# A change to a kernel

A Trainium2 kernel in Tile for eight cores. Each change is traced through the code before it is run; then its result is given, and at the end why.

## The inputs

From the reference program:

~~~python
kernel_name = 'mk_prb_d1_jaxref_r8_add70f'
~~~

The reference program's inputs, by name, type and shape, before any split over the cores:

~~~text
L0_attn_hidden_states: bfloat16 [4, 1024, 128]
L0_attn_W_q: bfloat16 [128, 128]
L0_attn_W_k: bfloat16 [128, 128]
L0_attn_W_v: bfloat16 [128, 128]
L0_attn_W_b: bfloat16 [128, 4]
L0_attn_conv_w_q: bfloat16 [128, 4]
L0_attn_conv_w_k: bfloat16 [128, 4]
L0_attn_conv_w_v: bfloat16 [128, 4]
L0_attn_fir_short_w: bfloat16 [4, 32, 3]
L0_attn_fir_long_w: bfloat16 [4, 32, 31]
L0_attn_W_fuse1: bfloat16 [512, 256]
L0_attn_b_fuse1: bfloat16 [256]
L0_attn_W_fuse2: bfloat16 [256, 16]
L0_attn_b_fuse2: bfloat16 [16]
L0_attn_others_log_tau: bfloat16 [4]
L0_attn_norm_w: bfloat16 [32]
L0_attn_W_o: bfloat16 [128, 128]
L0_ffn_Wgate: bfloat16 [128, 8]
L0_ffn_bgate: bfloat16 [8]
L0_ffn_W1: bfloat16 [8, 128, 256]
L0_ffn_b1: bfloat16 [8, 256]
L0_ffn_W2: bfloat16 [8, 128, 256]
L0_ffn_b2: bfloat16 [8, 256]
L0_ffn_Wg: bfloat16 [8, 256, 256]
L0_ffn_bg: bfloat16 [8, 256]
L0_ffn_Wl: bfloat16 [8, 256, 256]
L0_ffn_bl: bfloat16 [8, 256]
L0_ffn_W3: bfloat16 [8, 256, 128]
L0_ffn_b3: bfloat16 [8, 128]
~~~

## The kernel

This version passes the check below.

~~~python
import numpy as np
import ml_dtypes
import concourse.bass as bass
import concourse.tile as tile
from concourse import mybir
from concourse.libnrt import PhysicalAddress
from concourse.replica_groups import get_dma_mask_from_physical, logical_to_physical_core_id
BF = mybir.dt.bfloat16
F32 = mybir.dt.float32
ALU = mybir.AluOpType
AF = mybir.ActivationFunctionType
AX = mybir.AxisListType
POOL = mybir.EngineType.Pool
X = "L0_attn_hidden_states"
LEVELS = (2, 4, 8, 16, 32)
DIAG = 4096.0
HALO = 64
N = 512
def input_shard_spec():
    return {X: (("core_a", "core_b"), "hbm", None)}
def _consts():
    i = np.arange(128)
    r, c = i[:, None], i[None, :]
    blocks = {}
    blocks["ident"] = (r == c) * 1.0
    low = (r == c + 1) & (c % 2 == 0)
    blocks["m2l"] = low * 1.0 + (r == c) / DIAG
    blocks["m2u"] = low.T * 1.0 + (r == c) / DIAG
    blocks["dneg"] = (r == c) * -DIAG
    for b in LEVELS[:4]:
        same = (r // (2 * b)) == (c // (2 * b))
        blocks["mu%d" % b] = (same & ((r // b) % 2 == 0) & ((c // b) % 2 == 1)) * 1.0
    blocks["mA"] = (c >= r) * 1.0
    hb = (r // 32) == (c // 32)
    blocks["bo"] = hb * 1.0
    blocks["bo32"] = hb / 32.0
    blocks["rep"] = (r % 32 == c % 32) * 1.0
    blocks["ones"] = np.ones((128, 128))
    blocks["zero"] = np.zeros((128, 128))
    names = list(blocks)
    arr = np.concatenate([blocks[n] for n in names], axis=1).astype(ml_dtypes.bfloat16)
    return names, np.ascontiguousarray(arr)
def _route(arm, rank):
    me = int(arm) % 128
    base = arm.logical - arm.logical % 8
    phys = logical_to_physical_core_id(base + rank, arm.node_id_4)
    pa = PhysicalAddress.from_phys(phys, node_id=arm.node_id_4)
    return dict(pid=pa.pnc, routing_id=pa.rid, dma_engine_mask=get_dma_mask_from_physical(me, phys))
def kernel(tc, ins, outs):
    nc = tc.nc
    V, S, G, PE, SP = nc.vector, nc.scalar, nc.gpsimd, nc.tensor, nc.sync
    I = {k[3:]: v for k, v in ins.items()}
    x = ins[X]
    out = outs[0]
    names, arr = _consts()
    NCONST = arr.shape[1]
    cdram = nc.inline_tensor(arr, name="kconsts")
    from contextlib import ExitStack
    es = ExitStack()
    with es:
        cp = es.enter_context(tc.tile_pool(name="cp", bufs=1))
        wp = es.enter_context(tc.tile_pool(name="wp", bufs=2))
        psA = es.enter_context(tc.tile_pool(name="psA", bufs=4, space=bass.MemoryType.PSUM))
        psF = es.enter_context(tc.tile_pool(name="psF", bufs=3, space=bass.MemoryType.PSUM))
        psO = es.enter_context(tc.tile_pool(name="psO", bufs=1, space=bass.MemoryType.PSUM))
        dp = es.enter_context(tc.tile_pool(name="dp", bufs=1, space=bass.MemoryType.DRAM))
        def ct(name, shape, dt=BF):
            return cp.tile(shape, dt, name=name)
        def pa(dt=F32):
            return psA.tile([128, 512], dt, name="pa", tag="pa")
        def py_():
            return pa()[:, 0:256]
        def pf(dt=F32):
            return psF.tile([128, 512], dt, name="pf", tag="pf")
        x_h = ct("x_h", [HALO, 128])
        x_snd = ct("x_snd", [HALO, 128])
        recvS = ct("recvS", [128, 128])
        recv = ct("recv", [128, 8, 512])
        out_sb = ct("out_sb", [128, 4, 128])
        x_tm = ct("x_tm", [128, 4, 128])
        SP.dma_start(out=x_tm[:], in_=x[0].rearrange("(p t) d -> p t d", t=4))
        S.dma_start(out=x_snd[:], in_=x[0, 512 - HALO:512, :])
        ltau = ct("ltau", [128, 4])
        S.dma_start(out=ltau[:], in_=I["attn_others_log_tau"][:].partition_broadcast(128))
        wz = ct("wz", [128, 512])
        V.memset(wz[:].bitcast(F32), 0.0)
        G.memset(x_h[:].bitcast(F32), 0.0)
        G.memset(recvS[:].bitcast(F32), 0.0)
        G.memset(recv[:, 0:3].bitcast(F32), 0.0)
        V.memset(recv[:, 3:8].bitcast(F32), 0.0)
        ccm = es.enter_context(tc.collective(replica_groups=[list(range(8))], shared_outs=[x_h[:], recvS[:], recv[:]], sems=4))
        semH, semS, semO0, semO1 = ccm.sems
        S.preload_act_table_set("natural_log_exp_and_others")
        po = psO.tile([128, 512], F32, name="po", tag="po")
        for i in range(10):
            PE.matmul(po[:], lhsT=wz[:, 0:128], rhs=wz[:], start=True, stop=True)
        epsb = ct("epsb", [128, 4], F32)
        for i, v in enumerate((1e-5, 2e-6, 1e-6, 0.0)):
            V.memset(epsb[:, i:i + 1], v)
        def rsqrt(dst, src, ei, tmp):
            n = src.shape[0]
            S.activation(tmp, src, AF.Ln, bias=epsb[0:n, ei:ei + 1])
            return S.activation(dst, tmp, AF.Exp, scale=-0.5)
        cb = ct("cb", [128, NCONST])
        idt = ct("idt", [128, 128])
        SP.dma_start(out=idt[:], in_=cdram[:, 0:128])
        C = {n: cb[:, i * 128:(i + 1) * 128] for i, n in enumerate(names)}
        ident = idt[:]
        C["ident"] = ident
        wqkv = ct("wqkv", [128, 3, 128])
        cw = ct("cw", [128, 3, 512])
        ld = ((0, "attn_W_q", "attn_conv_w_q"), (1, "attn_W_k", "attn_conv_w_k"), (2, "attn_W_v", "attn_conv_w_v"))
        for i, w, c in (ld[1], ld[0], ld[2]):
            SP.dma_start(out=wqkv[:, i, :], in_=I[w][:, :])
            SP.dma_start(out=cw[:, i, :], in_=I[c][:, :].rearrange("c j -> (c j)").partition_broadcast(128))
            if i == 1:
                SP.dma_start(out=cb[:], in_=cdram[:, :])
        wb = ct("wb", [128, 4])
        SP.dma_start(out=wb[:], in_=I["attn_W_b"][:, :])
        wgate = ct("wgate", [128, 8])
        SP.dma_start(out=wgate[:], in_=I["ffn_Wgate"][:, :])
        bgate = ct("bgate", [128, 8])
        SP.dma_start(out=bgate[:], in_=I["ffn_bgate"][:].partition_broadcast(128))
        fsw = ct("fsw", [128, 3])
        flw = ct("flw", [128, 31])
        SP.dma_start(out=fsw[:], in_=I["attn_fir_short_w"][:, :, :].rearrange("h c j -> (h c) j"))
        SP.dma_start(out=flw[:], in_=I["attn_fir_long_w"][:, :, :].rearrange("h c j -> (h c) j"))
        W1 = ct("W1", [128, 8, 256])
        W2 = ct("W2", [128, 8, 256])
        Wg = ct("Wg", [128, 8, 2, 256])
        Wl = ct("Wl", [128, 8, 2, 256])
        W3 = ct("W3", [128, 8, 2, 128])
        b3 = ct("b3", [8, 128])
        wf1 = ct("wf1", [128, 4, 256])
        wf2 = ct("wf2", [128, 2, 16])
        bf2 = ct("bf2", [128, 16])
        nw = ct("nw", [128, 1])
        wo = ct("wo", [128, 128])
        brow = ct("brow", [66, 128])
        def load_ffn(lo, hi):
            SP.dma_start(out=W1[:, lo:hi], in_=I["ffn_W1"][lo:hi].rearrange("e h f -> h e f"))
            SP.dma_start(out=W2[:, lo:hi], in_=I["ffn_W2"][lo:hi].rearrange("e h f -> h e f"))
            for Wt, n in ((Wg, "Wg"), (Wl, "Wl"), (W3, "W3")):
                SP.dma_start(out=Wt[:, lo:hi].rearrange("h e k f -> h (e k) f"), in_=I["ffn_" + n][lo:hi].rearrange("e (k h) f -> h (e k) f", h=128))
        for i, n in enumerate(("b1", "b2", "bg", "bl")):
            SP.dma_start(out=brow[16 * i:16 * i + 16, :], in_=I["ffn_" + n][:, :].rearrange("e (k f) -> (e k) f", f=128))
        SP.dma_start(out=brow[64:66, :], in_=I["attn_b_fuse1"][:].rearrange("(k f) -> k f", f=128))
        load_ffn(0, 2)
        SP.dma_start(out=wf1[:], in_=I["attn_W_fuse1"][:, :].rearrange("(k p) f -> p k f", p=128))
        SP.dma_start(out=wf2[:], in_=I["attn_W_fuse2"][:, :].rearrange("(k p) f -> p k f", p=128))
        SP.dma_start(out=bf2[:], in_=I["attn_b_fuse2"][:].partition_broadcast(128))
        load_ffn(2, 5)
        for h in range(4):
            SP.dma_start(out=nw[32 * h:32 * h + 32, :], in_=I["attn_norm_w"][:].rearrange("(c o) -> c o", o=1))
        SP.dma_start(out=wo[:], in_=I["attn_W_o"][:, :])
        SP.dma_start(out=b3[:], in_=I["ffn_b3"][:, :])
        load_ffn(5, 8)
        for arm in tc.SwitchCoreId([POOL], n=128):
            rank = arm.logical % 8
            if rank % 2 == 0:
                ccm.remote_dma(x_h[:], x_snd[:], remote_sem=semH, **_route(arm, rank + 1))
            else:
                src = logical_to_physical_core_id(arm.logical - 1, arm.node_id_4)
                ne = bin(get_dma_mask_from_physical(src, int(arm) % 128)).count("1")
                ccm.wait_inc(semH, ne, acquire=[x_h[:]])
        hp = tc.high_priority(offset=1000000)
        hp.__enter__()
        st = ct("st", [128, 5, 6], F32)
        mv = ct("mv", [128, 5, 2], F32)
        rstd = ct("rstd", [128, 5], F32)
        for t in range(4):
            V.bn_stats(st[:, t], x_tm[:, t, :])
            V.bn_aggr(mv[:, t], st[:, t])
        lnv = ct("lnv", [128, 5], F32)
        lexp = rsqrt(rstd[:, 0:4], mv[:, 0:4, 1], 0, lnv[:, 0:4])
        xn = ct("xn", [128, 5, 128])
        for t in range(4):
            V.tensor_scalar(xn[:, t], x_tm[:, t, :], mv[:, t, 0:1], rstd[:, t:t + 1], ALU.subtract, ALU.mult)
        wf = ct("wf", [128, 3, 4, 128])
        for i in (1, 0, 2):
            G.tensor_mul(wf[:, i], wqkv[:, i, :].unsqueeze(1).to_broadcast([128, 4, 128]),
                         cw[:, i, :].rearrange("p (c j) -> p j c", j=4))
        xnT = ct("xnT", [128, HALO + N])
        xT = ct("xT", [128, N])
        px = pf(BF)
        for t in range(4):
            PE.transpose(px[:, t * 128:(t + 1) * 128], x_tm[:, t], ident)
        with tc.issue_after(lexp.ins):
            S.copy(xT[:].rearrange("d (p t) -> d t p", t=4), px[:].rearrange("d (t p) -> d t p", t=4))
        pn = pa(BF)
        for t in range(4):
            PE.transpose(pn[:, t * 128:(t + 1) * 128], xn[:, t], ident)
        xd = xnT[:, HALO:].rearrange("d (p t) -> d t p", t=4)
        V.tensor_copy(xd[:, 0:2], pn[:, 0:256].rearrange("d (t p) -> d t p", t=2))
        S.copy(xd[:, 2:4], pn[:, 256:512].rearrange("d (t p) -> d t p", t=2))
        for i in range(1):
            PE.matmul(po[:], lhsT=xn[:, 3], rhs=wz[:], start=True, stop=True)
        hst = V.bn_stats(st[0:HALO, 4], x_h[:])
        V.bn_aggr(mv[0:HALO, 4], st[0:HALO, 4])
        hexp = rsqrt(rstd[0:HALO, 4:5], mv[0:HALO, 4:5, 1], 0, lnv[0:HALO, 4:5])
        itau = ct("itau", [128, 4], F32)
        with tc.issue_after(hexp.ins):
            iexp = S.activation(itau[:], ltau[:], AF.Exp, scale=-1.0)
        with tc.issue_after(iexp.ins):
            spre = S.preload_act_table_set("silu_and_others")
        V.tensor_scalar(xn[0:HALO, 4], x_h[:], mv[0:HALO, 4, 0:1], rstd[0:HALO, 4:5], ALU.subtract, ALU.mult)
        xo = xnT[:, HALO:]
        kT = ct("kT", [128, N])
        qT = ct("qT", [128, N])
        VW = 32 + N + 4
        vT = ct("vT", [128, VW])
        def proj_main(i, mk):
            p = mk()
            for j in (3, 2, 1, 0):
                PE.matmul(p[:, 3 - j:], lhsT=wf[:, i, j], rhs=xnT[:, HALO:HALO - 3 + j + N], start=(j == 3), stop=False, skip_group_check=True)
            return p
        def proj_tail(i, p, dst):
            for j in (2, 1, 0):
                PE.matmul(p[:, 0:3 - j], lhsT=wf[:, i, j], rhs=xnT[:, HALO - 3 + j:HALO], start=False, stop=(j == 0), skip_group_check=True)
            return S.activation(dst, p[:], AF.Silu)
        pk = proj_main(1, pa)
        ph = pa(BF)
        PE.transpose(ph[:, 0:HALO], xn[0:HALO, 4], ident[0:HALO, 0:HALO])
        hcp = V.tensor_copy(xnT[:, 0:HALO], ph[:, 0:HALO])
        pq = proj_main(0, pa)
        proj_tail(1, pk, kT[:])
        proj_tail(0, pq, qT[:])
        PE.matmul(po[:], lhsT=C["zero"], rhs=xo, start=True, stop=False, skip_group_check=True)
        def tok(ap, t):
            return ap.rearrange("c (p t) -> c t p", t=4)[:, t, :]
        with tc.issue_after(hcp.ins):
            ftap = ct("ftap", [128, 34])
            V.tensor_copy(ftap[:, 0:31], flw[:])
            V.tensor_copy(ftap[:, 31:34], fsw[:])
            wcol = ct("wcol", [128, 4, 9])
            V.memset(wcol[:], 0.0)
            p = pa()
            ftm = ct("ftm", [128, 4, 34])
            V.tensor_mul(ftm[:], ftap[:].unsqueeze(1).to_broadcast([128, 4, 34]),
                         C["bo"].rearrange("p (h c) -> p h c", c=32)[:, :, 0:1].to_broadcast([128, 4, 34]))
            PE.matmul(p[:, 0:136], lhsT=C["rep"], rhs=ftm[:].rearrange("p h j -> p (h j)"), start=True, stop=True)
            pw = p[:, 0:136].rearrange("p (h j) -> p h j", h=4)
            for k in range(4):
                ks = slice(32 * k, 32 * k + 32)
                n = 8 if k < 3 else 7
                V.tensor_copy(wcol[ks, :, 0:n], pw[ks, :, k:k + 4 * n - 3:4])
                if k < 3:
                    V.tensor_copy(wcol[ks, :, 8:9], pw[ks, :, 31 + k:32 + k])
            wfir = ct("wfir", [128, 36, 32])
            G.tensor_mul(wfir[:], C["rep"][:, 0:32].unsqueeze(1).to_broadcast([128, 36, 32]),
                         wcol[:].rearrange("p h g -> p (h g)").unsqueeze(2).to_broadcast([128, 36, 32]))
        with tc.issue_after(hcp.ins):
            p = pf()
            for t in range(4):
                PE.matmul(p[:, t * 8:(t + 1) * 8], lhsT=tok(xT[:], t), rhs=wgate[:], start=True, stop=True)
            p2 = pf()
            PE.matmul(p2[:, 0:8], lhsT=C["ones"], rhs=wgate[:], start=True, stop=True)
            csg = ct("csg", [128, 8], F32)
            V.tensor_copy(csg[:], p2[:, 0:8])
            bgf = ct("bgf", [128, 8], F32)
            V.tensor_copy(bgf[:], bgate[:])
            gt = ct("gt", [128, 4, 8], F32)
            V.tensor_mul(gt[:], csg[:].unsqueeze(1).to_broadcast([128, 4, 8]), mv[:, 0:4, 0:1].to_broadcast([128, 4, 8]))
            V.tensor_tensor(gt[:], p[:, 0:32].rearrange("p (t e) -> p t e", t=4), gt[:], ALU.subtract)
        def halves(ap, b, which):
            return ap.rearrange("p t (n two b) -> p t n two b", two=2, b=b)[:, :, :, which, :]
        Uo = ct("Uo", [128, 4, 4, 4, 128])
        Yb = ct("Yb", [128, 5, 4, 4, 128])
        def zero_half(ap, b, which):
            f = ap.rearrange("p h t j -> p (h t) j").bitcast(F32)
            return G.memset(halves(f, b // 2, which), 0.0)
        zer = []
        for li, b in enumerate(LEVELS):
            if li < 4:
                zer.append(zero_half(Uo[:, li], b, 0))
                zer.append(zero_half(Yb[:, li], b, 1))
            else:
                zer.append(G.memset(Yb[:, li].bitcast(F32), 0.0))
        for z in zer:
            tc.add_manual_dep(z.ins, hst.ins.name, mybir.DependencyInfo(mybir.DependencyClass.Sync, mybir.DependencyReason.DATA))
        sqk = ct("sqk", [128, N])
        sqq = ct("sqq", [128, N])
        kp = ct("kp", [128, N])
        qn = ct("qn", [128, N])
        I32 = mybir.dt.int32
        def newton(dst, ms, w, nm):
            ni = ct(nm + "i", [128, w], I32)
            ny = ct(nm + "y", [128, w], I32)
            na = ct(nm + "a", [128, w], F32)
            nb = ct(nm + "b", [128, w], F32)
            V.tensor_single_scalar(ni[:], ms.bitcast(I32), 1, ALU.logical_shift_right)
            V.tensor_scalar(ny[:], ni[:], -1.0, 1597463007.0, ALU.mult, ALU.add)
            yc = ny[:].bitcast(F32)
            for k in range(2):
                V.tensor_mul(na[:], yc, yc)
                V.scalar_tensor_tensor(nb[:], na[:], -0.5, ms, ALU.mult, ALU.mult)
                V.scalar_tensor_tensor(dst if k == 1 else yc, nb[:], 1.5, yc, ALU.add, ALU.mult)
        boc = C["bo"].rearrange("p (h c) -> p h c", c=32)[:, :, 0]
        ms = ct("ms", [128, 48], F32)
        th = ct("thb", [128, 16], F32)
        ib = ct("ib", [128, 16], F32)
        pb = pa()
        for t in range(4):
            PE.matmul(pb[:, 4 * t:4 * t + 4], lhsT=xo[:, 128 * t:128 * t + 128], rhs=wb[:], start=True, stop=True)
        with tc.issue_after(spre.ins):
            S.activation(th[:], pb[:, 0:16], AF.Tanh, scale=0.5)
        V.tensor_scalar(th[:], th[:], 0.5, 0.5, ALU.mult, ALU.add)
        V.tensor_scalar(ms[:, 32:48], th[:], 1e-18, None, ALU.max)
        V.reciprocal(ib[:], ms[:, 32:48])
        V.tensor_mul(sqk[:], kT[:], kT[:])
        V.tensor_mul(sqq[:], qT[:], qT[:])
        V.memset(vT[:, 32 + N:], 0.0)
        pv0 = proj_main(2, pf)
        vsilu = proj_tail(2, pv0, vT[:, 32:32 + N])
        p = pf()
        for j in range(4):
            PE.matmul(p[:, 0:32], lhsT=wf[:, 2, j], rhs=xnT[:, HALO - 35 + j:HALO - 3 + j], start=(j == 0), stop=(j == 3))
        with tc.issue_after(vsilu.ins):
            vsilu = S.activation(vT[:, 0:32], p[:, 0:32], AF.Silu)
        ptk = pa(BF)
        for t in range(4):
            PE.transpose(ptk[:, t * 128:(t + 1) * 128], kT[:, t * 128:(t + 1) * 128], ident)
        pss = pa()
        for t in range(4):
            PE.matmul(pss[:, 4 * t:4 * t + 4], lhsT=sqk[:, 128 * t:128 * t + 128], rhs=boc, start=True, stop=True)
        for t in range(4):
            PE.matmul(pss[:, 16 + 4 * t:16 + 4 * t + 4], lhsT=sqq[:, 128 * t:128 * t + 128], rhs=boc, start=True, stop=True)
        bT = ct("bT", [128, 66], F32)
        p = pf(BF)
        PE.transpose(p[:, 0:66], brow[:], ident[0:66, 0:66])
        V.tensor_copy(bT[:], p[:, 0:66])
        hp.__exit__(None, None, None)
        V4 = ct("V4", [128, 4, VW - 4])
        pw_ = pa()
        for i in range(5):
            PE.matmul(pw_[:], lhsT=vT[:, 32:160], rhs=qT[:], start=True, stop=True)
        pe4 = pf()
        for h in range(4):
            hs = slice(32 * h, 32 * h + 32)
            p = pf()
            for k in range(4):
                ks = slice(32 * k, 32 * k + 32)
                PE.matmul(p[ks, :], lhsT=ident[hs, hs], rhs=vT[hs, k:k + 512], start=True, stop=True, tile_position=(32 * h, 32 * k))
            S.copy(V4[:, h, 0:512], p[:])
        for h in range(4):
            for k in range(4):
                ks = slice(32 * k, 32 * k + 32)
                PE.matmul(pe4[ks, 32 * h:32 * h + 32], lhsT=ident[:, 32 * h:32 * h + 32], rhs=vT[:, 512 + k:544 + k], start=True, stop=True, tile_position=(0, 32 * k))
        S.copy(V4[:, :, 512:544], pe4[:, 0:128].rearrange("p (h u) -> p h u", h=4))
        fl = ct("fl", [128, N])
        fs = ct("fs", [128, N])
        for dst, gs in ((fs, (8,)), (fl, tuple(range(8)))):
            p = pf()
            for g in gs:
                u = 30 if g == 8 else 2 + 4 * g
                for h in range(4):
                    PE.matmul(p[32 * h:32 * h + 32, :], lhsT=wfir[:, 9 * h + g], rhs=V4[:, h, u:u + N], start=(g == gs[0]), stop=(g == gs[-1]), tile_position=(0, 32 * h), skip_group_check=True)
            S.copy(dst[:], p[:])
        hp = tc.high_priority(offset=1000000)
        hp.__enter__()
        i2 = names.index("m2l")
        pm = {}
        def dneg(h):
            pm[h] = pa()
            PE.matmul(pm[h][:], lhsT=C["dneg"], rhs=ident.unsqueeze(1).to_broadcast([128, 4, 128]), start=True, stop=False, skip_group_check=True)
        V.scalar_tensor_tensor(ms[:, 0:16], pss[:, 0:16], 1e-6, ib[:], ALU.add, ALU.mult)
        V.tensor_scalar(ms[:, 16:32], pss[:, 16:32], 1e-6, None, ALU.add)
        rr = ct("rr", [128, 48])
        newton(rr[:], ms[:], 48, "n1")
        dneg(0)
        dneg(1)
        Kt = ct("Kt", [128, 4, 128])
        B = ct("B", [128, 4, 4, 64])
        V.tensor_mul(Kt[:].rearrange("p t (h d) -> p t h d", h=4), ptk[:].rearrange("p (t h d) -> p t h d", t=4, h=4)[:, 0:4],
                     rr[:, 0:16].rearrange("p (t h) -> p t h", h=4).unsqueeze(3).to_broadcast([128, 4, 4, 32]))
        p = pa(BF)
        for t in range(4):
            PE.transpose(p[:, t * 128:(t + 1) * 128], Kt[:, t], ident)
        kcp = V.tensor_copy(kp[:, 0:256], p[:, 0:256])
        S.copy(kp[:, 256:512], p[:, 256:512])
        rqx = ct("rqx", [128, 16, 32])
        G.tensor_copy(rqx[:], rr[:, 16:32].unsqueeze(2).to_broadcast([128, 16, 32]))
        G.tensor_copy(B[:, :, :, 32:64], Kt[:].rearrange("p t (h d) -> p t h d", h=4))
        sbt = ct("sbt", [128, 16])
        V.tensor_mul(sbt[:], th[:], rr[:, 32:48])
        with tc.issue_after(kcp.ins):
            V.tensor_mul(gt[:], gt[:], rstd[:, 0:4].unsqueeze(2).to_broadcast([128, 4, 8]))
            V.tensor_add(gt[:], gt[:], bgf[:].unsqueeze(1).to_broadcast([128, 4, 8]))
            m8 = ct("m8", [128, 4, 8], F32)
            for t in range(4):
                V.max(m8[:, t], gt[:, t])
            dd = ct("dd", [128, 4], F32)
            V.tensor_tensor(dd[:], m8[:, :, 0], m8[:, :, 1], ALU.subtract)
            with tc.issue_after(spre.ins):
                S.activation(dd[:], dd[:], AF.Tanh, scale=0.5)
            w2 = ct("w2", [128, 4], F32)
            V.tensor_scalar(w2[:], dd[:], -0.5, 0.5, ALU.mult, ALU.add)
            g1 = ct("g1", [128, 4, 8], F32)
            g2 = ct("g2", [128, 4, 8], F32)
            V.tensor_tensor(g1[:], gt[:], m8[:, :, 0:1].to_broadcast([128, 4, 8]), ALU.is_ge)
            V.tensor_tensor(g2[:], gt[:], m8[:, :, 1:2].to_broadcast([128, 4, 8]), ALU.is_ge)
            V.tensor_mul(g1[:], g1[:], dd[:].unsqueeze(2).to_broadcast([128, 4, 8]))
            V.tensor_mul(g2[:], g2[:], w2[:].unsqueeze(2).to_broadcast([128, 4, 8]))
            comb = ct("comb", [128, 4, 8])
            V.tensor_add(comb[:], g1[:], g2[:])
        TTT = ct("TTT", [128, 4, 1024])
        def Tv(h, w):
            return TTT[:, h, 512 * w:512 * w + 512].rearrange("p (t j) -> p t j", t=4)
        nM = ct("nM", [128, 4, 4, 128])
        AT = ct("AT", [128, 4, 4, 128])
        def bct(ap):
            return ap.unsqueeze(1).to_broadcast([128, 4, ap.shape[-1]])
        def mask_half(ap, b, which):
            m = ap.rearrange("p (n two b) -> p n two b", two=2, b=b)[:, :, which, :]
            return m.unsqueeze(1).to_broadcast([128, 4, 128 // (2 * b), b])
        m2lu = cb[:, i2 * 128:(i2 + 2) * 128]
        for g in range(2):
            for h in (2 * g, 2 * g + 1):
                if h not in pm:
                    dneg(h)
            for t in range(4):
                ts = slice(128 * t, 128 * t + 128)
                for h in (2 * g, 2 * g + 1):
                    hs = slice(32 * h, 32 * h + 32)
                    PE.matmul(pm[h][:, ts], lhsT=kp[hs, ts], rhs=kp[hs, ts], start=False, stop=True, skip_group_check=True)
            for h in (2 * g, 2 * g + 1):
                S.activation(nM[:, h].rearrange("p t j -> p (t j)"), pm[h][:], AF.Copy, scale=-1.0)
                V.tensor_mul(TTT[:, h, 0:1024].rearrange("p (w t j) -> p w t j", w=2, t=4),
                             nM[:, h].unsqueeze(1).to_broadcast([128, 2, 4, 128]),
                             m2lu.rearrange("p (w j) -> p w j", w=2).unsqueeze(2).to_broadcast([128, 2, 4, 128]))
                V.tensor_mul(halves(Uo[:, 0, h], 2, 1), halves(nM[:, h], 2, 1), mask_half(C["mu2"], 2, 1))
        for li, b in enumerate(LEVELS[:4]):
            if li >= 1:
                for h in range(4):
                    G.tensor_mul(halves(Uo[:, li, h], b, 1), halves(nM[:, h], b, 1), mask_half(C["mu%d" % b], b, 1))
        p = pf(BF)
        for t in range(4):
            PE.transpose(p[:, t * 128:(t + 1) * 128], vT[:, 32 + t * 128:32 + (t + 1) * 128], ident)
        with tc.issue_after(kcp.ins):
            V.tensor_mul(B[:, :, :, 0:32], p[:].rearrange("p (t h d) -> p t h d", t=4, h=4)[:, 0:4],
                         sbt[:].rearrange("p (t h) -> p t h", h=4).unsqueeze(3).to_broadcast([128, 4, 4, 32]))
        p = pf()
        for t in range(4):
            PE.matmul(p[:, t * 128:(t + 1) * 128], lhsT=rqx[:, 4 * t:4 * t + 4].rearrange("p h c -> p (h c)"), rhs=ident, start=True, stop=True)
        with tc.issue_after(kcp.ins):
            V.tensor_mul(qn[:], qT[:], p[:])
        combT = ct("combT", [8, N])
        p = pf(BF)
        for t in range(4):
            PE.transpose(p[0:8, t * 128:(t + 1) * 128], comb[:, t], ident)
        S.copy(combT[:].rearrange("e (p t) -> e t p", t=4), p[0:8, :].rearrange("e (t p) -> e t p", t=4))
        cdr = dp.tile([8, N], BF, name="cdr")
        SP.dma_start(out=cdr[:, :], in_=combT[:])
        cbc = ct("cbc", [128, 8, N])
        SP.dma_start(out=cbc[:], in_=cdr[:, :].partition_broadcast(128))
        hp.__exit__(None, None, None)
        def bias(i, e, f):
            c = 16 * i + 2 * e + f
            return bT[:, c:c + 1]
        zz = {}
        ss = {}
        def pick(late):
            return pa() if late else pf()
        def ffn_x(e, late=False):
            z = wp.tile([128, 2, N], BF, name="z", bufs=4)
            zz[e] = z
            for f in range(2):
                fsl = slice(f * 128, (f + 1) * 128)
                p1 = pick(late)
                PE.matmul(p1[:], lhsT=W1[:, e, fsl], rhs=xo, start=True, stop=True)
                x1 = wp.tile([128, N], BF, name="x1", bufs=3)
                S.activation(x1[:], p1[:], AF.Identity, bias=bias(0, e, f))
                p2 = pick(late)
                PE.matmul(p2[:], lhsT=W2[:, e, fsl], rhs=xo, start=True, stop=True)
                if e >= EZ or f == 1:
                    x2 = wp.tile([128, N], BF, name="x2", bufs=3)
                    S.activation(x2[:], p2[:], AF.Identity, bias=bias(1, e, f))
                    (V if e >= EZ else G).tensor_mul(z[:, f], x1[:], x2[:])
                else:
                    V.scalar_tensor_tensor(z[:, f], p2[:], bias(1, e, f), x1[:], ALU.add, ALU.mult)
        def ffn_g(e, after, late=False):
            z = zz[e]
            for f in range(2):
                fsl = slice(f * 128, (f + 1) * 128)
                p1 = pf()
                for k in range(2):
                    PE.matmul(p1[:], lhsT=Wg[:, e, k, fsl], rhs=z[:, k], start=(k == 0), stop=(k == 1))
                sg = wp.tile([128, N], BF, name="sg")
                with tc.issue_after(after.ins):
                    act = S.activation(sg[:], p1[:], AF.Silu, bias=bias(2, e, f))
                sc = wp.tile([128, N], BF, name="sc", bufs=4)
                (V if e == 7 else G).tensor_mul(sc[:], sg[:], cbc[:, e])
                ss[e, f] = sc
            return act
        def ffn_l(e, late=False):
            z = zz[e]
            oo = wp.tile([128, 2, N], BF, name="oo")
            for f in range(2):
                fsl = slice(f * 128, (f + 1) * 128)
                p2 = pick(late)
                for k in range(2):
                    PE.matmul(p2[:], lhsT=Wl[:, e, k, fsl], rhs=z[:, k], start=(k == 0), stop=(k == 1))
                if e >= 2 and f == 0:
                    lb = wp.tile([128, N], BF, name="lb")
                    S.activation(lb[:], p2[:], AF.Identity, bias=bias(3, e, f))
                    V.tensor_mul(oo[:, f], lb[:], ss[e, f][:])
                else:
                    V.scalar_tensor_tensor(oo[:, f], p2[:], bias(3, e, f), ss[e, f][:], ALU.add, ALU.mult)
            if e == 7:
                zz["oo"] = oo
                return
            for t in range(4):
                for f in range(2):
                    PE.matmul(po[:, t * 128:(t + 1) * 128], lhsT=tok(oo[:, f], t), rhs=W3[:, e, f], start=False, stop=False, skip_group_check=True)
        EA, EB, EZ = 4, 5, 3
        ffn_x(0)
        for t in range(4):
            PE.matmul(po[:, t * 128:(t + 1) * 128], lhsT=tok(combT[:], t), rhs=b3[:], start=False, stop=False, skip_group_check=True)
        for h in range(4):
            hs = slice(32 * h, 32 * h + 32)
            p = pf()
            for t in range(4):
                ts = slice(128 * t, 128 * t + 128)
                PE.matmul(p[:, ts], lhsT=kp[hs, ts], rhs=qn[hs, ts], start=True, stop=True)
            ATr = wp.tile([128, N], BF, name="ATr", bufs=4)
            S.copy(ATr[:], p[:])
            G.tensor_mul(AT[:, h], ATr[:].rearrange("p (t j) -> p t j", t=4), bct(C["mA"]))
        ffn_x(1)
        for e in range(EA):
            last_silu = ffn_g(e, spre)
            ffn_x(e + 2)
            ffn_l(e)
        hp = tc.high_priority(offset=1000000)
        hp.__enter__()
        def two(ap, b, which):
            return ap.rearrange("p (n two b) -> p n two b", two=2, b=b)[:, :, which, :]
        def mg_y(li, h):
            b = LEVELS[li]
            py = py_()
            yv = py.rearrange("p (t n b) -> p t n b", t=4, b=b)
            for t in range(4):
                PE.matmul(yv[:, t], lhsT=Uo[:, li, h, t] if b < 32 else nM[:, h, t], rhs=two(Tv(h, 0)[:, t], b, 0), start=True, stop=True)
            if b < 32:
                S.copy(halves(Yb[:, li, h], b, 0), yv)
            else:
                S.copy(Yb[32:64, li, h, :, 0:32], yv[32:64, :, 0])
                S.copy(Yb[96:128, li, h, :, 64:96], yv[96:128, :, 1])
        def mg_z(li, h):
            b = LEVELS[li]
            last = b == 32
            Y = Yb[:, li, h]
            pz = pa()
            pv = pz[:].rearrange("p (w t n b) -> p w t n b", w=2, t=4, b=b)
            for t in range(4):
                if not last:
                    PE.matmul(pv[:, 0, t], lhsT=Tv(h, 1)[:, t], rhs=two(Y[:, t], b, 0), start=True, stop=True)
                PE.matmul(pv[:, 1, t], lhsT=Y[:, t], rhs=two(Tv(h, 1)[:, t], b, 1), start=True, stop=True)
            V.tensor_add(halves(Tv(h, 1), b, 1), halves(Tv(h, 1), b, 1), pv[:, 1])
            if not last:
                V.tensor_add(halves(Tv(h, 0), b, 0), halves(Tv(h, 0), b, 0), pv[:, 0])
        units = [(li, h) for li in range(5) for h in range(4)]
        mg_y(*units[0])
        for i in range(len(units)):
            if i + 1 < len(units):
                mg_y(*units[i + 1])
            mg_z(*units[i])
        Ysb = ct("Ysb", [64, 4, 4, 64])
        Ud = ct("Ud", [128, 4, 128])
        Wn = ct("Wn", [128, 4, 128])
        def uw_y(h):
            py = py_()
            pv = py.rearrange("p (t d) -> p t d", t=4)
            for t in range(4):
                PE.matmul(pv[0:64, t], lhsT=Tv(h, 1)[0:64, t, 0:64], rhs=B[0:64, t, h], start=True, stop=True)
            S.copy(Ysb[:, h], pv[0:64])
        def uw_z(h):
            pz = pa()
            zv = pz[:, 0:256].rearrange("p (t d) -> p t d", t=4)
            for t in range(4):
                PE.matmul(zv[64:128, t], lhsT=nM[0:64, h, t, 64:128], rhs=Ysb[:, h, t], start=True, stop=True, tile_position=(0, 64))
            V.tensor_add(B[64:128, :, h], B[64:128, :, h], zv[64:128])
        def uw_u(h):
            hs = slice(32 * h, 32 * h + 32)
            pu = pa()
            uv = pu[:, 0:256].rearrange("p (t d) -> p t d", t=4)
            for t in range(4):
                PE.matmul(uv[:, t], lhsT=Tv(h, 1)[:, t], rhs=B[:, t, h], start=True, stop=True)
            V.tensor_copy(Ud[:, :, hs], uv[:, :, 0:32])
            S.activation(Wn[:, :, hs], uv[:, :, 32:64], AF.Copy, scale=-1.0)
        uw_y(0)
        for h in range(4):
            if h + 1 < 4:
                uw_y(h + 1)
            uw_z(h)
            if h:
                uw_u(h - 1)
        uw_u(3)
        Gt = ct("Gt", [128, 4, 128])
        Nt = ct("Nt", [128, 4, 128])
        p = pa()
        for t in range(4):
            PE.matmul(p[:, t * 128:(t + 1) * 128], lhsT=Wn[:, t], rhs=Kt[:, t], start=True, stop=False)
            PE.matmul(p[:, t * 128:(t + 1) * 128], lhsT=ident, rhs=ident, start=False, stop=True)
        V.tensor_mul(Gt[:], p[:].rearrange("p (t j) -> p t j", t=4), bct(C["bo"]))
        p = pa()
        for t in range(4):
            PE.matmul(p[:, t * 128:(t + 1) * 128], lhsT=Kt[:, t], rhs=Ud[:, t], start=True, stop=True)
        V.tensor_mul(Nt[:], p[:].rearrange("p (t j) -> p t j", t=4), bct(C["bo"]))
        qt = ct("qt", [128, N])
        p = pa()
        for t in range(4):
            for h in range(4):
                PE.matmul(p[32 * h:32 * h + 32, t * 128:(t + 1) * 128], lhsT=Wn[:, t, 32 * h:32 * h + 32], rhs=AT[:, h, t], start=True, stop=True, tile_position=(0, 32 * h))
        V.tensor_add(qt[:], qn[:], p[:])
        pd = pa()
        PE.matmul(pd[:], lhsT=C["zero"], rhs=qn[:], start=True, stop=False, skip_group_check=True)
        for t in range(4):
            ts = slice(128 * t, 128 * t + 128)
            for h in range(4):
                PE.matmul(pd[32 * h:32 * h + 32, ts], lhsT=Ud[:, t, 32 * h:32 * h + 32], rhs=AT[:, h, t], start=False, stop=False, tile_position=(0, 32 * h), skip_group_check=True)
        SPt = [None]
        xs = ct("SP1", [128, 256])
        p = pa()
        PE.matmul(p[:, 0:128], lhsT=Gt[:, 0], rhs=ident, start=True, stop=True)
        S.copy(xs[:, 128:256], p[:, 0:128])
        V.tensor_copy(xs[:, 0:128], Nt[:, 0])
        SPt.append(xs)
        for t in range(1, 4):
            w = 256 if t < 3 else 128
            xs2 = ct("SP%d" % (t + 1), [128, 256])
            p = pa()
            PE.matmul(p[:, 0:w], lhsT=Gt[:, t], rhs=SPt[t][:, 0:w], start=True, stop=True)
            V.tensor_add(xs2[:, 0:128], p[:, 0:128], Nt[:, t])
            if t < 3:
                S.copy(xs2[:, 128:256], p[:, 128:256])
            SPt.append(xs2)
        Send = SPt[4][:, 0:128]
        for arm in tc.SwitchCoreId([POOL], n=128):
            rank = arm.logical % 8
            if rank % 2 == 0:
                r = _route(arm, rank + 1)
                ccm.remote_dma(recvS[:], Send, remote_sem=semS, **r)
            else:
                src = logical_to_physical_core_id(arm.logical - 1, arm.node_id_4)
                ne = bin(get_dma_mask_from_physical(src, int(arm) % 128)).count("1")
                ccm.wait_inc(semS, ne, acquire=[recvS[:]])
        qp = ct("qp", [128, N])
        V.tensor_copy(qp[:, 0:128], qt[:, 0:128])
        p = pa()
        for t in range(1, 4):
            PE.matmul(p[:, t * 128:(t + 1) * 128], lhsT=SPt[t][:, 128:256], rhs=qt[:, t * 128:(t + 1) * 128], start=True, stop=True)
        S.copy(qp[:, 128:512], p[:, 128:512])
        for t in range(1, 4):
            ts = slice(128 * t, 128 * t + 128)
            PE.matmul(pd[:, ts], lhsT=SPt[t][:, 0:128], rhs=qt[:, ts], start=False, stop=False, skip_group_check=True)
        PE.matmul(pd[:], lhsT=recvS[:], rhs=qp[:], start=False, stop=True, skip_group_check=True)
        dT = ct("dT", [128, N])
        S.activation(dT[:], pd[:], AF.Copy)
        hid = B[:].rearrange("p (f t) h d -> p f (t h d)", f=2)
        for f in range(2):
            p = pa()
            for k, r in enumerate((xo, fs[:], fl[:], dT[:])):
                PE.matmul(p[:], lhsT=wf1[:, k, f * 128:(f + 1) * 128], rhs=r, start=(k == 0), stop=(k == 3))
            with tc.issue_after(last_silu.ins):
                gel = S.activation(hid[:, f], p[:], AF.Gelu, bias=bT[:, 64 + f:65 + f])
        p = pa()
        for t in range(4):
            for f in range(2):
                PE.matmul(p[:, t * 16:(t + 1) * 16], lhsT=hid[:, f, t * 128:(t + 1) * 128], rhs=wf2[:, f], start=(f == 0), stop=(f == 1))
        lg = ct("lg", [128, 4, 4, 4], F32)
        V.tensor_add(lg[:].rearrange("p t h j -> p t (h j)"), p[:, 0:64].rearrange("p (t c) -> p t c", t=4), bct(bf2[:]))
        zt = ct("zt", [128, 16, 4], F32)
        lgv = lg[:].rearrange("p t h j -> p (t h) j")
        V.tensor_mul(zt[:, :, 0:3].rearrange("p (t h) j -> p t h j", t=4), lg[:, :, :, 0:3],
                     itau[:].unsqueeze(1).unsqueeze(3).to_broadcast([128, 4, 4, 3]))
        mx = ct("mx", [128, 16], F32)
        V.tensor_reduce(mx[:], zt[:, :, 0:3], axis=AX.X, op=ALU.max)
        V.tensor_tensor(zt[:, :, 0:3], zt[:, :, 0:3], mx[:].unsqueeze(2).to_broadcast([128, 16, 3]), ALU.subtract)
        V.tensor_copy(zt[:, :, 3:4], lgv[:, :, 3:4])
        th = ct("tg", [128, 16, 4], F32)
        S.activation(th[:], zt[:], AF.Tanh, scale=0.5)
        den = ct("den", [128, 16, 3], F32)
        ex = ct("ex", [128, 16, 3], F32)
        V.tensor_scalar(den[:], th[:, :, 0:3], -1.0, 1.0, ALU.mult, ALU.add)
        V.reciprocal(den[:], den[:])
        V.scalar_tensor_tensor(ex[:], th[:, :, 0:3], 1.0, den[:], ALU.add, ALU.mult)
        sm = ct("sm", [128, 16], F32)
        V.tensor_reduce(sm[:], ex[:], axis=AX.X, op=ALU.add)
        pr = ct("pr", [128, 16], F32)
        V.tensor_scalar(pr[:], th[:, :, 3], 0.5, 0.5, ALU.mult, ALU.add)
        pv_ = ct("pv_", [128, 16], F32)
        V.tensor_scalar(pv_[:], pr[:], 0.09, 0.9, ALU.mult, ALU.add)
        V.tensor_mul(pv_[:], pv_[:], pr[:])
        wgt = ct("wgt", [128, 16], F32)
        V.tensor_scalar(wgt[:], pv_[:], -1.0, 1.0, ALU.mult, ALU.add)
        V.reciprocal(sm[:], sm[:])
        V.tensor_mul(wgt[:], wgt[:], sm[:])
        pp = ct("pp", [128, 16, 4])
        V.tensor_mul(pp[:, :, 0:3], ex[:], wgt[:].unsqueeze(2).to_broadcast([128, 16, 3]))
        V.tensor_copy(pp[:, :, 3], pv_[:])
        ppr = TTT[:, 0:2].rearrange("p a (j t h c) -> p (a j) t h c", j=2, t=4, h=4)
        for j in range(4):
            (V if j % 2 else G).tensor_copy(ppr[:, j].rearrange("p t h c -> p (t h) c"), pp[:, :, j].unsqueeze(2).to_broadcast([128, 16, 32]))
        acc = nM[:].rearrange("p h t j -> p h (t j)")
        for j, src in enumerate((fs[:], fl[:], dT[:], vT[:, 32:32 + N])):
            p = pa()
            for t in range(4):
                PE.matmul(p[:, t * 128:(t + 1) * 128], lhsT=ppr[:, j, t].rearrange("p h c -> p (h c)"), rhs=ident, start=True, stop=True)
            V.tensor_mul(acc[:, j], src, p[:])
        o = ct("o", [128, N])
        osum = pa()
        for j in range(4):
            PE.matmul(osum[:], lhsT=ident, rhs=acc[:, j], start=(j == 0), stop=(j == 3))
        osq = ct("osq", [128, N])
        S.activation(osq[:], osum[:], AF.Square)
        S.copy(o[:], osum[:])
        p = pa()
        for t in range(4):
            PE.matmul(p[:, 4 * t:4 * t + 4], lhsT=osq[:, t * 128:(t + 1) * 128], rhs=C["bo32"].rearrange("p (h c) -> p h c", c=32)[:, :, 0], start=True, stop=True)
        ms = ct("ms2", [128, 16], F32)
        V.tensor_scalar(ms[:], p[:, 0:16], 1e-5, None, ALU.add)
        rms = ct("rms", [128, 16])
        newton(rms[:], ms[:], 16, "n2")
        rmsr = ct("rmsr", [128, 16, 32])
        V.tensor_copy(rmsr[:], rms[:].unsqueeze(2).to_broadcast([128, 16, 32]))
        orn = pa()
        for t in range(4):
            PE.matmul(orn[:, t * 128:(t + 1) * 128], lhsT=rmsr[:, 4 * t:4 * t + 4].rearrange("p h c -> p (h c)"), rhs=ident, start=True, stop=True)
        on = ct("on", [128, N])
        V.tensor_mul(on[:], o[:], orn[:])
        hp.__exit__(None, None, None)
        nwf = ct("nwf", [128, 1], F32)
        V.tensor_copy(nwf[:], nw[:])
        won = ct("won", [128, 128])
        V.tensor_scalar(won[:], wo[:], nwf[:], None, ALU.mult)
        if EA + 2 < 8:
            ffn_x(EA + 2)
        for e in range(EA, 8):
            ffn_g(e, gel)
            if e + 3 < 8:
                ffn_x(e + 3, e >= EB)
            ffn_l(e, e >= EB)
        outv = out_sb[:].rearrange("p t d -> p (t d)")
        xv = x_tm[:].rearrange("p t d -> p (t d)")
        for t in range(4):
            PE.matmul(po[:, t * 128:(t + 1) * 128], lhsT=tok(on[:], t), rhs=won[:], start=False, stop=False, skip_group_check=True)
        last = zz["oo"]
        for hf in range(2):
            cs = slice(256 * hf, 256 * hf + 256)
            for t in (2 * hf, 2 * hf + 1):
                for f in range(2):
                    PE.matmul(po[:, t * 128:(t + 1) * 128], lhsT=tok(last[:, f], t), rhs=W3[:, 7, f], start=False, stop=(f == 1), skip_group_check=True)
            V.tensor_add(outv[:, cs], xv[:, cs], po[:, cs])
        of = out[:, :, :].rearrange("b s d -> (b s) d").rearrange("(r p t) d -> p r (t d)", r=8, t=4)
        for hf, sem in ((0, semO0), (1, semO1)):
            cs = slice(256 * hf, 256 * hf + 256)
            for arm in tc.SwitchCoreId([POOL], n=128):
                rank = arm.logical % 8
                if rank:
                    ccm.remote_dma(recv[:, rank, cs], outv[:, cs], remote_sem=sem, **_route(arm, 0))
                else:
                    tot = 0
                    for r in range(1, 8):
                        src = logical_to_physical_core_id(arm.logical + r, arm.node_id_4)
                        tot += bin(get_dma_mask_from_physical(src, int(arm) % 128)).count("1")
                    ccm.wait_inc(sem, tot, acquire=[recv[:, :, cs]])
        for hf in range(2):
            cs = slice(256 * hf, 256 * hf + 256)
            SP.dma_start(out=of[:, 0, cs], in_=outv[:, cs])
        for hf in range(2):
            cs = slice(256 * hf, 256 * hf + 256)
            SP.dma_start(out=of[:, 1:8, cs], in_=recv[:, 1:8, cs])
~~~

## The check

Each version is built for the chip and then run in the instruction-level simulator with its race detector on. The run must end, and the outputs must be finite and agree with the reference within bounds. A version can fail by a data race, a semaphore race, a deadlock, NaN or inf, wrong values, a read of memory that it has not written, or a refusal by the build. The simulator fills memory that was never written with NaN and refuses most reads of bytes that still belong to an earlier tile. Tile gives a tile its slot at its first write; tiles of one tag take their slots in the order in which the code first writes them, while other ready work may be reordered; a deadlock over slots is found when the kernel is built.

## Change 1, to the kernel above

~~~diff
--- before.py
+++ after.py
@@ -60,18 +60,27 @@
     with es:
         cp = es.enter_context(tc.tile_pool(name="cp", bufs=1))
         wp = es.enter_context(tc.tile_pool(name="wp", bufs=2))
-        psA = es.enter_context(tc.tile_pool(name="psA", bufs=4, space=bass.MemoryType.PSUM))
-        psF = es.enter_context(tc.tile_pool(name="psF", bufs=3, space=bass.MemoryType.PSUM))
+        psA = es.enter_context(tc.tile_pool(name="psA", bufs=1, space=bass.MemoryType.PSUM))
+        psF = es.enter_context(tc.tile_pool(name="psF", bufs=1, space=bass.MemoryType.PSUM))
         psO = es.enter_context(tc.tile_pool(name="psO", bufs=1, space=bass.MemoryType.PSUM))
         dp = es.enter_context(tc.tile_pool(name="dp", bufs=1, space=bass.MemoryType.DRAM))
         def ct(name, shape, dt=BF):
             return cp.tile(shape, dt, name=name)
+        rot = {"pa": 0, "pf": 0}
+        held = set()
+        def bank(pool, nm, n, dt):
+            i = rot[nm]
+            while (nm, i % n) in held:
+                i += 1
+            rot[nm] = i + 1
+            w = 512
+            return pool.tile([128, w], dt, name="%s%d" % (nm, i), offset=2048 * (i % n))
         def pa(dt=F32):
-            return psA.tile([128, 512], dt, name="pa", tag="pa")
+            return bank(psA, "pa", 4, dt)
         def py_():
             return pa()[:, 0:256]
         def pf(dt=F32):
-            return psF.tile([128, 512], dt, name="pf", tag="pf")
+            return bank(psF, "pf", 3, dt)
         x_h = ct("x_h", [HALO, 128])
         x_snd = ct("x_snd", [HALO, 128])
         recvS = ct("recvS", [128, 128])
@@ -613,6 +622,7 @@
                 PE.matmul(p[32 * h:32 * h + 32, t * 128:(t + 1) * 128], lhsT=Wn[:, t, 32 * h:32 * h + 32], rhs=AT[:, h, t], start=True, stop=True, tile_position=(0, 32 * h))
         V.tensor_add(qt[:], qn[:], p[:])
         pd = pa()
+        held.add(("pa", (rot["pa"] - 1) % 4))
         PE.matmul(pd[:], lhsT=C["zero"], rhs=qn[:], start=True, stop=False, skip_group_check=True)
         for t in range(4):
             ts = slice(128 * t, 128 * t + 128)
@@ -656,6 +666,7 @@
         PE.matmul(pd[:], lhsT=recvS[:], rhs=qp[:], start=False, stop=True, skip_group_check=True)
         dT = ct("dT", [128, N])
         S.activation(dT[:], pd[:], AF.Copy)
+        held.clear()
         hid = B[:].rearrange("p (f t) h d -> p f (t h d)", f=2)
         for f in range(2):
             p = pa()
~~~

### Trace

**Step 1. The diff, hunk by hunk.**
- Pools: `psA` goes from `bufs=4` to `bufs=1`, and `psF` from 3 to 1. `psO` stays at one bank.
- `bank(pool, nm, n, dt)`: each call makes a tile named `pa<i>` or `pf<i>` at byte offset `2048 * (i % n)`, skipping banks in `held`. The shared tags `pa` and `pf` disappear.
- `pa()` rotates over 4 banks and `pf()` over 3. `py_()` goes through `pa()`.
- `held.add(("pa", (rot["pa"] - 1) % 4))` follows `pd = pa()`.
- `held.clear()` follows the copy of `pd` into `dT`.

**Step 2. Space and shape.** An fp32 tile is 512 × 4 = 2048 B, one bank. A BF tile is 1024 B at the start of a bank. The highest offsets are 6144 (pa) and 4096 (pf). If the offset places the tiles, the banks are 4 + 3 + 1 = 8, which the Trainium skill's "PSUM — Partial Sum Buffer" gives as the full count. No tile straddles a bank. How the builder sizes a pool of offset tiles is not in the printed lines.

**Step 3. First `pa` indices.** `pn`=0 (b0), `pk`=1 (b1), `ph`=2 (b2), `pq`=3 (b3), the tap tile 4 (b0), `pb`=5 (b1), `ptk`=6 (b2), `pss`=7 (b3), `pw_`=8 (b0). Is each earlier holder finished in the code? `pn` is copied to `xd` before tile 4. `pk` is read by `proj_tail(1, pk, ...)` before `pb`. `ph` is read by `hcp` before `ptk`. `pq` is read by its silu before `pss`. Tile 4 is read into `wcol` before `pw_`. These all close.

**Step 4. `dneg` against `ptk`.** `dneg(0)` takes 9 (b1) and `dneg(1)` takes 10 (b2). `ptk` is also on b2, and its reader `V.tensor_mul(Kt[:]..., ptk[:]...)` stands after `dneg(1)` in the code. Does this form a cycle? `pm[1]` must wait for the `Kt` multiply. That multiply needs `rr` and `ptk`; `rr` comes from `pss` and `ib`, through Vector work only. None of these needs `pm[1]`. Even if the PE queue stops at this matmul, the `ptk` transposes and `pss` matmuls can stand ahead of it. The result is a delay, not a cycle. The next `p = pa(BF)` is 11 (b3), where `pss` is already read.

**Step 5. Remaining `pm`.** `dneg(2)` is 12 (b0), after `pw_`, which has no reader. `dneg(3)` is 13 (b1), and `pm[0]` was read into `nM` in the `g=0` trip. `pm[1]` is read in that trip too, before 14 (b2).

**Step 6. The merge loops.** `mg_y` unit 0 is 14 (b2). Trip 0 takes 15 for y1 and 16 for z0. A middle trip i=10 takes 35 (b3) and 36 (b0). The last trip, i=19, takes only z19 = 53 (b1). Each tile is read inside the function that made it, so no earlier tile stays open over four calls. `uw_*` takes 54 to 65 and is likewise local. Tiles 66 (Gt), 67 (Nt) and 68 (qt) are read at once.

**Step 7. `pd` and `held`.** `pd` is 69, b1, and `rot` becomes 70, so the stored bank is 69 % 4 = 1, which is correct. The Gt transpose is 70 (b2), t=1 is 71 (b3), and t=2 is 72 (b0). At t=3, 73 % 4 = 1 is held, so it becomes 74 (b2); tile 70 has been read. The `qp` tile is 75 (b3). Without the skip, tile 73 would wait for `pd`, while `pd` needs its send through `Send`; the skip removes that cycle. After `dT`, the hid tiles are 76 (b0) and 77 (b1). Both consume `dT`, so waiting for the release of `pd` adds no cycle.

**Step 8. Tail of `pa`.** The logits tile is 78 (b2). The acc tiles are 79 to 82 (b3, b0, b1, b2), `osum` is 83 (b3), the square sum 84 (b0) and `orn` 85 (b1). `osum` is read by Square and copy. Late `ffn_l` for e=5, 6, 7 takes 86 to 91, each read locally. No span is too long.

**Step 9. `pf` indices.** `px`=0, gate tiles 1 and 2, `pv0`=3 (b0), 4 (b1), and the `bT` tile 5 (b2). `pe4`=6 (b0), and the h loop takes 7, 8, 9, 10 on b1, b2, b0, b1. Tile 9 shares b0 with `pe4`, whose call is earlier but whose first write follows the h loop. A slot is given at the first write, so tile 9 is copied to `V4[:, 2, 0:512]` and released, then `pe4` is written. If `pe4` went first, its matmuls need only `ident` and `vT`, and its copy writes columns 512:544, disjoint from 0:512. Neither order closes a cycle through exact byte ranges.

**Step 10. Later `pf`.** fs is 11 (b2), fl 12 (b0), and the transposed v, rqx and comb tiles are 13, 14, 15. `ffn_x(0)` takes 16 to 19 and the AT tiles are 20 to 23. Each is read before the third later call. In `ffn_g(4)` two tiles stay open until `gel`, whose chain takes new tiles only from `pa`; `fs` and `fl` were made from earlier `pf` tiles.

**Step 11. Can `pd` seize b1 early?** Its first matmul needs only `C["zero"]` and `qn`, ready long before the merges. The one-tag rule formerly ordered it. Now the names differ. If overlapping offset tiles were taken in any ready order, `pd` could hold b1 while merge tiles 17, 21 and others need it, and `pd` itself needs `Ud` from them: a deadlock at build. If overlaps follow code order, tile 65 (b1) is released first and the cycle is absent. The printed lines do not show which rule applies, and the Trainium skill does not say.

**Step 12. Accumulation bits.** Does sharing a bank between groups disturb a sum? "PSUM — Partial Sum Buffer" says `first_mm` clears the whole bank on the quadrants written, so another group inside `pd`'s bank would break it. The held skip keeps b1 free from 70 through 75. `pk` and `pq` each have their own bank, and their tails finish before reuse. `po` is in `psO`.

**Step 13. Weighing.** No cycle follows in code order, and no bank is handed out while its holder depends on the newcomer. The riskiest new access is the write of `pd` and the reuse around it, closed for later tiles by `while (nm, i % n) in held`. The remaining doubt is the early start of `pd`, which would appear as a deadlock. The forecast is a pass, by a narrow margin, with deadlock next.

Verdict before the run: it passes the check (chance of passing: 56 in 100).

### Result

The version passed the check.

## Why change 1 passed

A near version deadlocked:

~~~text
concourse.bass_interp.DeadlockException: Deadlock detected!
Tile pa73_1467 (needed by I-1468, InstMatmult from kernel.py::638) is waiting for a slot of tag 'offset=2048 bytes=2048 bufs=1 align_bytes=32' of pool 'psA' (bufs=1); all of that tag's slots are held by pa69_1433.
Tile pf67_1770 (needed by I-1771, InstMatmult from kernel.py::480) is waiting for a slot of tag 'offset=2048 bytes=2048 bufs=1 align_bytes=32' of pool 'psF' (bufs=1); all of that tag's slots are held by pf64_1751.
[cut]
~~~

From that version to this one:

~~~diff
--- before.py
+++ after.py
@@ -68,6 +68,9 @@
             return cp.tile(shape, dt, name=name)
         rot = {"pa": 0, "pf": 0}
+        held = set()
         def bank(pool, nm, n, dt):
             i = rot[nm]
+            while (nm, i % n) in held:
+                i += 1
             rot[nm] = i + 1
             w = 512
@@ -620,4 +623,5 @@
         V.tensor_add(qt[:], qn[:], p[:])
         pd = pa()
+        held.add(("pa", (rot["pa"] - 1) % 4))
         PE.matmul(pd[:], lhsT=C["zero"], rhs=qn[:], start=True, stop=False, skip_group_check=True)
         for t in range(4):
@@ -663,4 +667,5 @@
         dT = ct("dT", [128, N])
         S.activation(dT[:], pd[:], AF.Copy)
+        held.clear()
         hid = B[:].rearrange("p (f t) h d -> p f (t h d)", f=2)
         for f in range(2):
~~~

The easiest place to break is `pd`. It is tile 69, offset 2048 × (69 % 4) = 2048, and stays open from the `C["zero"]` matmul until `S.activation(dT[:], pd[:], AF.Copy)`. Meanwhile tiles 70, 71 and 72 take banks 2, 3 and 0. The `t=3` tile would be 73, bank 1 again.

The near version lacks `held` and deadlocks there: "pa73_1467 ... all of that tag's slots are held by pa69_1433". The cycle follows from the code: tile 73 feeds `SPt[4]`, that is `Send`. The send `ccm.remote_dma(recvS[:], Send, ...)` reads it, and other arms of the same `tc.SwitchCoreId` acquire `recvS` for the receiving cores. All arms are in one traced program, and the last `pd` matmul, `lhsT=recvS[:]`, reads the acquired buffer, so it comes after that block. Only after it can `pd` be copied and released. The pf67/pf64 line is likely downstream: 64 is the first tile of `ffn_g(4)`, its Silu is issued after `gel`, and `gel` needs `dT`.

Here `held.add(("pa", (rot["pa"] - 1) % 4))` stores bank 1, and `while (nm, i % n) in held` moves tile 73 to 74, bank 2, whose tile 70 is already read. `held.clear()` comes after the copy.

The deciding rule comes from the message and the given slot rule: each offset, here always with `bytes=2048`, is a tag with `bufs=1`, and tiles of one tag are first written in code order. The original kernel had four shared slots with no fixed bank.

On a chip. No chip run of this version is shown, and a pass in the simulator leaves that open.

The trace in hindsight. The forecast was right. Step 7 decided it: `pd` is 69, tile 73 would land on bank 1, and the skip gives 74; the message prints the same pair, 73 and 69. The recount agrees: merge tiles 14 to 53, `uw_*` 54 to 65, `pe4` 6 against tile 9, late tiles 86 to 91.

Step 11's doubt was left open as builder behaviour. The message names `offset=2048` as a tag with one buffer, so the same-tag rule puts `pd` after tile 65. The pass also settles step 2's doubt about sizing: eight banks fit. Step 4's remark on PE queue position was a guess, though the dependency argument beside it suffices.

To carry over. When shared PSUM slots become a fixed rotation over offsets, number the calls made while a long-lived accumulator is open, and check that none landing on its bank is needed before the accumulator can be released.
